# A change to a kernel

A Trainium2 kernel in Tile for eight cores. Each change is traced through the code before it is run; then its result is given, and at the end why.

## The inputs

From the reference program:

~~~python
kernel_name = 'mk_seq_preln_d1_jaxref_r4_49629d'
~~~

The reference program's inputs, by name, type and shape, before any split over the cores:

~~~text
L0_attn_x: bfloat16 [16, 512, 256]
L0_attn_wq: bfloat16 [256, 256]
L0_attn_bq: bfloat16 [256]
L0_attn_wk: bfloat16 [256, 256]
L0_attn_bk: bfloat16 [256]
L0_attn_wv: bfloat16 [256, 256]
L0_attn_bv: bfloat16 [256]
L0_attn_wbeta: bfloat16 [256, 16]
L0_attn_bbeta: bfloat16 [16]
L0_attn_wo: bfloat16 [256, 256]
L0_attn_bo: bfloat16 [256]
L0_attn_w1: bfloat16 [256, 1024]
L0_attn_b1: bfloat16 [1024]
L0_attn_w2: bfloat16 [1024, 256]
L0_attn_b2: bfloat16 [256]
L0_attn_ln1_scale: bfloat16 [256]
L0_attn_ln2_scale: bfloat16 [256]
L0_ffn_weight: bfloat16 [256, 256]
L0_ffn_disha: bfloat16 [64, 256]
~~~

## The kernel

This version passes the check below.

~~~python
import numpy as np
import ml_dtypes
import concourse.bass as bass
import concourse.tile as tile
from concourse import mybir
from concourse.kernels.custom_comms import mesh
BF = mybir.dt.bfloat16
F32 = mybir.dt.float32
I32 = mybir.dt.int32
AF = mybir.ActivationFunctionType
OP = mybir.AluOpType
AX = mybir.AxisListType
P = 128
MAGIC = float(0x5F3759DF)
LAG = 9.0
def input_shard_spec():
    return {"L0_attn_x": (("core_a", "core_b", "hbm"), None, None)}
def _consts():
    p = np.arange(P)
    c = np.zeros((P, 800), np.float32)
    c[:, 0:128] = np.eye(P)
    c[0, 128:256] = 1.0
    t = np.arange(32)
    c[:, 256:288] = (p[:, None] % 32 <= t[None, :]).astype(np.float32)
    c[:, 288:416] = (p[:, None] // 16 == p[None, :] // 16).astype(np.float32)
    tt = np.arange(16)
    c[:, 416:672] = -(tt[None, :] <= tt[:, None]).astype(np.float32).reshape(1, 256)
    c[:, 672:800] = -c[:, 288:416]
    f = np.zeros((P, 2), np.float32)
    f[:, 0] = (p % 32 < 16).astype(np.float32)
    f[:, 1] = (p % 32 >= 16).astype(np.float32)
    return c.astype(ml_dtypes.bfloat16), f
def kernel(tc, ins, outs):
    nc = tc.nc
    out = outs[0]
    x = ins["L0_attn_x"]
    g = {k[3:]: v for k, v in ins.items()}
    cb, cf = _consts()
    cb_d = nc.inline_tensor(cb)
    cf_d = nc.inline_tensor(cf)
    U4, H = 4, 16
    UO = (0, 1, 2, 3)
    NS = U4 * H
    from contextlib import ExitStack, nullcontext
    with ExitStack() as es:
        W = es.enter_context(tc.tile_pool(name="w", bufs=1))
        S = es.enter_context(tc.tile_pool(name="s", bufs=2))
        S1 = es.enter_context(tc.tile_pool(name="s1", bufs=1))
        S4 = es.enter_context(tc.tile_pool(name="s4", bufs=4))
        PB = es.enter_context(tc.tile_pool(name="pb", bufs=7, space=bass.MemoryType.PSUM))
        PZ = es.enter_context(tc.tile_pool(name="pz", bufs=1, space=bass.MemoryType.PSUM))
        def bank(dt=F32, alt=False):
            n = 512 if dt == F32 else 1024
            return PB.tile([P, n], dt, name="tl" if alt else "fr", tag="tl" if alt else "fr", bufs=3 if alt else 4)
        warm = W.tile([P, 1], F32, name="warm")
        nc.vector.memset(warm[:], 0.0)
        nc.scalar.activation(out=warm[:], in_=warm[:], func=AF.Gelu_apprx_tanh)
        mm, tr = nc.tensor.matmul, nc.tensor.transpose
        wz = S.tile([P, 256], BF, name="wz", tag="kj")
        nc.vector.memset(wz[:], 0.0)
        scr = bank()
        for _ in range(34):
            mm(scr[:, 0:256], lhsT=wz[:, 0:128], rhs=wz[:], start=True, stop=True)
        xs = []
        for s in range(2):
            xt = W.tile([P, U4, 256], BF, name=f"x{s}")
            for b in range(2):
                (nc.sync if b == 0 else nc.scalar).dma_start(out=xt[:].rearrange("p (i b) d -> p b i d", b=2)[:, b], in_=x[b, 256 * s:256 * s + 256].rearrange("(i p) d -> p i d", p=P))
            xs.append(xt)
            if s == 0:
                cst = W.tile([P, 800], BF, name="cst")
                nc.sync.dma_start(out=cst[:], in_=cb_d[:])
                wraw = S.tile([P, 2, 784], BF, name="wraw", tag="gt")
                lnb = W.tile([P, 14], BF, name="lnb")
                nc.scalar.dma_start(out=lnb[:, 0:2], in_=g["attn_ln1_scale"].rearrange("(k p) -> p k", p=P))
                for nm, o, n in (("attn_wq", 0, 256), ("attn_wk", 256, 256), ("attn_wv", 512, 256), ("attn_wbeta", 768, 16)):
                    nc.sync.dma_start(out=wraw[:, :, o:o + n], in_=g[nm].rearrange("(k p) n -> p k n", p=P))
        ident = cst[:, 0:128]
        onesrow = cst[:, 128:256]
        cmask = cst[:, 256:288]
        dmask = cst[:, 288:416]
        tmask = cst[:, 416:672]
        dneg = cst[:, 672:800]
        brow = W.tile([P, 528], BF, name="brow")
        brow2 = W.tile([P, 512], BF, name="brow2")
        nc.vector.memset(brow[:].bitcast(F32), 0.0)
        for nm, o, n in (("attn_bk", 0, 256), ("attn_bv", 256, 256), ("attn_bbeta", 512, 16)):
            nc.scalar.dma_start(out=brow[0:1, o:o + n], in_=g[nm].rearrange("(o n) -> o n", o=1))
        nc.scalar.dma_start(out=lnb[:, 12:14], in_=g["attn_bq"].rearrange("(k p) -> p k", p=P))
        csf = W.tile([P, 2], F32, name="csf")
        nc.scalar.dma_start(out=csf[:], in_=cf_d[:])
        nc.scalar.dma_start(out=lnb[:, 2:4], in_=g["attn_ln2_scale"].rearrange("(k p) -> p k", p=P))
        nc.scalar.dma_start(out=lnb[:, 4:12], in_=g["attn_b1"].rearrange("(m p) -> p m", p=P))
        for nm, o in (("attn_bo", 0), ("attn_b2", 256)):
            nc.scalar.dma_start(out=brow2[:, o:o + 256], in_=g[nm].rearrange("(o n) -> o n", o=1).broadcast_to([P, 256]))
        wo = W.tile([P, 2, 256], BF, name="wo")
        nc.sync.dma_start(out=wo[:], in_=g["attn_wo"].rearrange("(k p) n -> p k n", p=P))
        w1 = W.tile([P, 2, 1024], BF, name="w1")
        nc.sync.dma_start(out=w1[:], in_=g["attn_w1"].rearrange("(k p) n -> p k n", p=P))
        w2 = W.tile([P, 8, 256], BF, name="w2")
        nc.sync.dma_start(out=w2[:], in_=g["attn_w2"].rearrange("(k p) n -> p k n", p=P))
        wf = W.tile([P, 2, 256], BF, name="wf")
        nc.sync.dma_start(out=wf[:], in_=g["ffn_weight"].rearrange("(k p) n -> p k n", p=P))
        dsh = W.tile([P, 256], BF, name="dsh")
        nc.sync.dma_start(out=dsh[0:64, :], in_=g["ffn_disha"][:, :])
        nc.sync.dma_start(out=dsh[64:128, :], in_=g["ffn_disha"][:, :])
        lnf = W.tile([P, 14], F32, name="lnf")
        nc.vector.tensor_copy(out=lnf[:, 0:2], in_=lnb[:, 0:2])
        wqkv = W.tile([P, 2, 784], BF, name="wqkv")
        perm = lambda t_, o: t_[:, o:o + 16]
        for k in range(2):
            nc.scalar.activation(out=wqkv[:, k, 0:768], in_=wraw[:, k, 0:768], func=AF.Copy, scale=lnf[:, k:k + 1])
            nc.scalar.activation(out=wqkv[:, k, 768:784].rearrange("p (j g q) -> p g j q", j=4, g=2), in_=wraw[:, k, 768:784].rearrange("p (g j q) -> p g j q", g=2, j=4), func=AF.Copy, scale=lnf[:, k:k + 1])
        bbs = W.tile([P, 16], BF, name="bbs")
        nc.vector.tensor_copy(out=bbs[:].rearrange("p (j g q) -> p g j q", j=4, g=2), in_=brow[:, 512:528].rearrange("p (g j q) -> p g j q", g=2, j=4))
        nc.vector.tensor_copy(out=lnf[:, 2:14], in_=lnb[:, 2:14])
        Tbd = W.tile([P, NS, 128], BF, name="Tbd")
        Gbd = W.tile([P, NS, 128], BF, name="Gbd")
        Pbs = [W.tile([P, NS, 128], BF, name=f"Pb{s}") for s in range(2)]
        for t_ in (Gbd, Tbd, Pbs[0], Pbs[1]):
            nc.gpsimd.memset(t_[:].rearrange("p n t -> p (n t)").bitcast(F32), 0.0)
        def rsqrt(xin, n, tag, iters=2):
            y = S.tile([P, n], F32, name="rs_y" + tag)
            t = S.tile([P, n], F32, name="rs_t" + tag)
            nc.vector.tensor_scalar(out=y[:].bitcast(I32), in0=xin.bitcast(I32), scalar1=-0.5, scalar2=MAGIC, op0=OP.mult, op1=OP.add)
            for _ in range(iters):
                nc.vector.tensor_tensor(out=t[:], in0=xin, in1=y[:], op=OP.mult)
                nc.vector.scalar_tensor_tensor(out=t[:], in0=t[:], scalar=-0.5, in1=y[:], op0=OP.mult, op1=OP.mult)
                nc.vector.scalar_tensor_tensor(out=y[:], in0=t[:], scalar=1.5, in1=y[:], op0=OP.add, op1=OP.mult)
            return y
        state = {}
        pz = PZ.tile([P, 64], F32, name="pz")
        hinst = [None]
        def front(s):
            mv = S.tile([P, U4, 2], F32, name="mv")
            with (tc.issue_after(hinst[0].ins) if s else nullcontext()):
                for u in range(U4):
                    st = S4.tile([P, 6], F32, name="st")
                    nc.vector.bn_stats(out=st[:], in_=xs[s][:, u, :])
                    nc.vector.bn_aggr(out=mv[:, u, :], in_=st[:])
            ve = S.tile([P, 2, U4], F32, name="ve")
            nc.vector.tensor_scalar(out=ve[:, 0, :], in0=mv[:, :, 1], scalar1=1e-5, scalar2=None, op0=OP.add)
            nc.vector.tensor_scalar(out=ve[:, 1, :], in0=mv[:, :, 1], scalar1=1.0 + 1e-6, scalar2=1e-11, op0=OP.mult, op1=OP.add)
            rs2 = rsqrt(ve[:].rearrange("p a u -> p (a u)"), 2 * U4, "a")
            rstd, rc = rs2[:, 0:U4], rs2[:, U4:2 * U4]
            x1 = W.tile([P, U4, 256], BF, name=f"x1_{s}")
            h = S1.tile([P, U4, 256], BF, name="h")
            for u in range(U4):
                hinst[0] = nc.vector.tensor_scalar(out=h[:, u, :], in0=xs[s][:, u, :], scalar1=mv[:, u, 0:1], scalar2=rc[:, u:u + 1], op0=OP.subtract, op1=OP.mult)
            yield 0
            hT = S1.tile([P, 2, 512], BF, name="hT")
            for k in range(2):
                pt = bank(BF, k == 1)
                for u in range(U4):
                    tr(pt[:, u * 128:(u + 1) * 128], h[:, u, k * 128:(k + 1) * 128], ident)
                nc.scalar.copy(out=hT[:, k, :], in_=pt[:, 0:512])
            yield 2
            KV = W.tile([P, U4, 2, 256], BF, name=f"KV{s}")
            ss = S.tile([P, U4, H], F32, name="ss")
            for u in range(U4):
                p1 = bank(F32, u % 2 == 1)
                for k in range(2):
                    mm(p1[:], lhsT=hT[:, k, u * 128:(u + 1) * 128], rhs=wqkv[:, k, 256:768], start=(k == 0), stop=False)
                mm(p1[:], lhsT=onesrow, rhs=brow[:, 0:512], start=False, stop=True)
                nc.scalar.copy(out=KV[:, u, :, :].rearrange("p a e -> p (a e)"), in_=p1[:])
                ksq = S.tile([P, 256], BF, name="ksq", tag="kj")
                nc.scalar.activation(out=ksq[:], in_=p1[:, 0:256], func=AF.Square)
                nc.vector.tensor_reduce(out=ss[:, u, :], in_=ksq[:].rearrange("p (h e) -> p h e", e=16), axis=AX.X, op=OP.add)
            yield 6
            KQT = W.tile([P, 2, 2, 512], BF, name=f"KQT{s}")
            for gi in range(2):
                pq = bank()
                for k in range(2):
                    mm(pq[:], lhsT=wqkv[:, k, gi * 128:(gi + 1) * 128], rhs=hT[:, k, :], start=(k == 0), stop=(k == 1))
                nc.scalar.activation(out=KQT[:, gi, 1, :], in_=pq[:], func=AF.Identity, bias=lnf[:, 12 + gi:13 + gi])
            pbt = bank()
            for u in range(U4):
                sl = slice(u * 16, u * 16 + 16)
                for k in range(2):
                    mm(pbt[:, sl], lhsT=hT[:, k, u * 128:(u + 1) * 128], rhs=wqkv[:, k, 768:784], start=(k == 0), stop=False)
                mm(pbt[:, sl], lhsT=onesrow, rhs=bbs[:], start=False, stop=True)
            bt = S.tile([P, NS], F32, name="bt")
            nc.scalar.activation(out=bt[:], in_=pbt[:, 0:64], func=AF.Tanh, scale=0.5)
            beta = S.tile([P, NS], BF, name="beta")
            nc.vector.tensor_scalar(out=beta[:], in0=bt[:], scalar1=0.5, scalar2=0.5, op0=OP.mult, op1=OP.add)
            ssf = ss[:].rearrange("p u h -> p (u h)")
            yk = rsqrt(ssf, NS, "k")
            nk = S.tile([P, U4, H], F32, name="nk")
            nkf = nk[:].rearrange("p u h -> p (u h)")
            nc.vector.tensor_tensor(out=nkf, in0=ssf, in1=yk[:], op=OP.mult)
            nc.vector.tensor_scalar(out=nkf, in0=nkf, scalar1=1e-6, scalar2=None, op0=OP.add)
            nc.vector.reciprocal(out=nkf, in_=nkf)
            for u in range(U4):
                kv_ = KV[:, u, 0, :].rearrange("p (h e) -> p h e", e=16)
                nc.vector.tensor_tensor(out=kv_, in0=kv_, in1=nk[:, u, :].unsqueeze(2).broadcast_to([P, H, 16]), op=OP.mult)
            yield 12
            KTm = S1.tile([P, 2, 2, 512], BF, name="KTm")
            pt = bank(BF)
            for gi in range(2):
                for u in range(U4):
                    tr(pt[:, gi * 512 + u * 128:gi * 512 + (u + 1) * 128], KV[:, u, 0, gi * 128:(gi + 1) * 128], ident)
            nc.scalar.copy(out=KQT[:, :, 0, :], in_=pt[:].rearrange("p (g n) -> p g n", g=2))
            for q in range(2):
                nc.vector.tensor_scalar(out=KTm[:, q, :, :], in0=KQT[:, :, 0, :], scalar1=csf[:, q:q + 1], scalar2=None, op0=OP.mult)
            yield 15
            GP = S.tile([P, NS, 2, 32], BF, name="GP")
            for up in range(2):
                gb = [bank() for _ in range(4)]
                yield 15 + 3 * up
                for u2 in range(2):
                    u = up * 2 + u2
                    for gq in range(4):
                        gi, q = gq // 2, gq % 2
                        for r in range(4):
                            tk = slice(u * 128 + 32 * r, u * 128 + 32 * r + 32)
                            for j in range(4):
                                sl = slice(32 * j, 32 * j + 32)
                                mm(gb[j][32 * r:32 * r + 32, (u2 * 4 + gq) * 64:(u2 * 4 + gq + 1) * 64].rearrange("p (a t) -> p a t", a=2),
                                                 lhsT=KTm[sl, q, gi, tk], rhs=KQT[sl, gi, :, tk], start=True, stop=True)
                for j in range(4):
                    dst = GP[:].rearrange("p (u j m) a t -> p u j (m a t)", u=4, j=4)[:, 2 * up:2 * up + 2, j, :]
                    nc.scalar.copy(out=dst, in_=gb[j][:].rearrange("p (u n) -> p u n", u=2))
                praw = GP[:, 32 * up:32 * up + 32, 1, :]
                nc.vector.tensor_tensor(out=praw, in0=praw, in1=cmask.unsqueeze(1).broadcast_to([P, 32, 32]), op=OP.mult)
            for r in range(4):
                nc.sync.dma_start(out=Pbs[s][32 * r:32 * r + 32, :, 32 * r:32 * r + 32], in_=GP[32 * r:32 * r + 32, :, 1, :])
            yield 22
            for u in range(U4):
                nc.gpsimd.tensor_scalar(out=x1[:, u, :], in0=xs[s][:, u, :], scalar1=mv[:, u, 0:1], scalar2=rstd[:, u:u + 1], op0=OP.subtract, op1=OP.mult)
                nc.gpsimd.tensor_tensor(out=x1[:, u, :], in0=x1[:, u, :], in1=brow2[:, 0:256], op=OP.add)
                nc.gpsimd.tensor_tensor(out=xs[s][:, u, :], in0=xs[s][:, u, :], in1=brow2[:, 256:512], op=OP.add)
            bl_p = bank(BF)
            for hf in range(2):
                sl = slice(64 * hf, 64 * hf + 64)
                tr(bl_p[sl, 0:64], beta[sl, :], cst[sl, 64 * hf:64 * hf + 64])
            nbl = S.tile([P, 4, 16], BF, name="nbl")
            nc.vector.tensor_scalar(out=nbl[:].rearrange("p u t -> p (u t)"), in0=bl_p[:, 0:64], scalar1=-1.0, scalar2=None, op0=OP.mult)
            BM = S1.tile([P, 16, 4, 16], BF, name="BM")
            for u in range(4):
                nc.gpsimd.tensor_tensor(out=BM[:, :, u, :], in0=tmask.rearrange("p (t j) -> p t j", t=16), in1=nbl[:, u, :].unsqueeze(1).broadcast_to([P, 16, 16]), op=OP.mult)
            AL = S1.tile([P, 16, 16, 4], BF, name="AL")
            for par in range(2):
                gl = bank(BF, par == 1)
                for t in range(16):
                    for hf in range(2):
                        sl = slice(64 * hf, 64 * hf + 64)
                        tr(gl[sl, t * 64:(t + 1) * 64], GP[sl, :, 0, par * 16 + t], cst[sl, 64 * hf:64 * hf + 64])
                glv = gl[:].rearrange("p (t c q s) -> p c t q s", t=16, c=2, q=2)
                for c2 in range(2):
                    nc.vector.tensor_tensor(out=AL[:, :, :, c2 * 2 + par], in0=glv[:, c2, :, par, :], in1=nbl[:, c2 * 2 + par, :].unsqueeze(2).broadcast_to([P, 16, 16]), op=OP.mult)
            nc.gpsimd.memset(AL[:].rearrange("p t s u -> p (t s) u")[:, 0:256:17, :], 1.0)
            yield 27
            for t in range(1, 15):
                n = 15 - t
                tmp = S.tile([P, 56 * 4], BF, name="tmp")
                tv = tmp[:, 0:n * t * 4].rearrange("p (s j u) -> p s j u", s=n, j=t)
                nc.vector.tensor_tensor(out=tv, in0=AL[:, t + 1:16, t, :].unsqueeze(2).broadcast_to([P, n, t, 4]), in1=AL[:, t, 0:t, :].unsqueeze(1).broadcast_to([P, n, t, 4]), op=OP.mult)
                nc.vector.tensor_tensor(out=AL[:, t + 1:16, 0:t, :], in0=AL[:, t + 1:16, 0:t, :], in1=tv, op=OP.add)
            yield 37
            TL = S1.tile([P, 16, 4, 16], BF, name="TL")
            nc.vector.tensor_tensor(out=TL[:], in0=AL[:].rearrange("p t s u -> p t u s"), in1=BM[:], op=OP.mult)
            tp = bank(BF, True)
            for t in range(16):
                for hf in range(2):
                    sl = slice(64 * hf, 64 * hf + 64)
                    tr(tp[sl, t * 64:(t + 1) * 64], TL[sl, t, :, :].rearrange("p u s -> p (u s)"), cst[sl, 64 * hf:64 * hf + 64])
            Tc = S1.tile([P, NS, 2, 16], BF, name="Tc")
            tpv = tp[:].rearrange("p (t n) -> p n t", t=16)
            nc.scalar.activation(out=Tc[:, :, 0, :], in_=tpv, func=AF.Copy, scale=csf[:, 0:1])
            nc.vector.tensor_scalar(out=Tc[:, :, 1, :], in0=tpv, scalar1=csf[:, 1:2], scalar2=None, op0=OP.mult)
            if s == 1:
                yield "X0"
            for r in range(4):
                nc.sync.dma_start(out=Gbd[32 * r:32 * r + 16, :, 32 * r + 16:32 * r + 32], in_=GP[32 * r:32 * r + 16, :, 0, 16:32])
            for r, eng in ((2, nc.scalar.copy), (0, nc.vector.tensor_copy), (3, nc.gpsimd.tensor_copy), (1, nc.vector.tensor_copy)):
                eng(out=Tbd[32 * r:32 * r + 32, :, 32 * r:32 * r + 32], in_=Tc[32 * r:32 * r + 32, :, :, :].rearrange("p n q t -> p n (q t)"))
            yield 42
            Xf = S.tile([P, U4, 2, 256], BF, name="Xf")
            hslot = lambda hh: (hh % 8) // 2 * 4 + hh // 8 * 2 + hh % 2
            cv = lambda t_, hh: t_.rearrange("p (a e) -> p a e", a=2)[:, :, hh * 16:(hh + 1) * 16]
            fl = lambda t_: t_.rearrange("p a e -> p (a e)")
            X0 = S1.tile([P, U4, 2, 256], BF, name="X0", tag="Tc")
            B1 = S1.tile([P, U4, 2, 256], BF, name="B1", tag="KTm")
            def apply(M, src, evac):
                for u in UO:
                    pa = bank(F32, u % 2 == 1)
                    for hh in range(H):
                        mm(cv(pa[:], hh), lhsT=M[:, u * 16 + hslot(hh), :], rhs=src[:, u, :, hh * 16:(hh + 1) * 16], start=True, stop=True)
                    evac(u, pa)
            apply(Tbd, KV, lambda u, pa: nc.scalar.mul(out=fl(X0[:, u]), in_=pa[:], mul=-1.0))
            yield 44
            for u in UO:
                pa = bank(F32, u % 2 == 1)
                mm(pa[:], lhsT=ident, rhs=fl(KV[:, u]), start=True, stop=False)
                for hh in range(H):
                    mm(cv(pa[:], hh), lhsT=Gbd[:, u * 16 + hslot(hh), :], rhs=X0[:, u, :, hh * 16:(hh + 1) * 16], start=False, stop=(hh == H - 1))
                (nc.vector.tensor_copy if u % 2 else nc.scalar.copy)(out=fl(B1[:, u]), in_=pa[:])
            yield 46
            apply(Tbd, B1, lambda u, pa: nc.scalar.copy(out=fl(Xf[:, u]), in_=pa[:]))
            done[f"X{s}"] = 1
            yield 49
            WTn = S.tile([P, 2, 512], BF, name="WTn")
            pt = bank(BF)
            for gi in range(2):
                for u in range(U4):
                    tr(pt[:, gi * 512 + u * 128:gi * 512 + (u + 1) * 128], Xf[:, u, 0, gi * 128:(gi + 1) * 128], ident)
            nc.scalar.mul(out=WTn[:].rearrange("p g n -> p (g n)"), in_=pt[:], mul=-1.0)
            yield 50
            if s == 1:
                yield "scan0"
            Fb = S1.tile([P, 2, 4, 4, 128], BF, name="Fb")
            Dc = S1.tile([P, 8, 4, 16], BF, name="Dc")
            def trans_op(i2):
                fb = [bank() for _ in range(4)]
                for bg in range(4):
                    u, gi = i2 * 2 + bg // 2, bg % 2
                    gs = slice(gi * 128, gi * 128 + 128)
                    for r in range(4):
                        qs = slice(32 * r, 32 * r + 32)
                        mm(fb[r][:, bg * 128:(bg + 1) * 128], lhsT=Xf[qs, u, 0, gs], rhs=KV[qs, u, 0, gs], start=True, stop=True)
                for r in range(4):
                    nc.vector.tensor_tensor(out=Fb[:, i2, r, :, :], in0=fb[r][:].rearrange("p (m n) -> p m n", m=4), in1=dneg.unsqueeze(1).broadcast_to([P, 4, 128]), op=OP.mult)
            trans_op(0)
            yield 51
            db = [bank() for _ in range(4)]
            for i2 in range(2):
                for bg in range(4):
                    u, gi = i2 * 2 + bg // 2, bg % 2
                    for j in range(4):
                        hs = slice(gi * 128 + 32 * j, gi * 128 + 32 * j + 32)
                        o = i2 * 128 + bg * 32
                        for r in range(4):
                            qs = slice(32 * r, 32 * r + 32)
                            mm(db[r][32 * j:32 * j + 32, o:o + 32], lhsT=KV[qs, u, 0, hs], rhs=Xf[qs, u, 1, hs], start=True, stop=True)
            for r in range(4):
                dv = db[r][:, 0:256].rearrange("p (m e) -> p m e", e=32)
                dt_ = S1.tile([P, 8, 16], F32, name="dt")
                nc.scalar.activation(out=dt_[:], in_=dv[:, :, 0:16], func=AF.Copy, scale=csf[:, 0:1])
                nc.vector.scalar_tensor_tensor(out=Dc[:, 2 * r:2 * r + 2].rearrange("p i m e -> p (i m) e"), in0=dv[:, :, 16:32], scalar=csf[:, 1:2], in1=dt_[:], op0=OP.mult, op1=OP.add)
            yield 53
            trans_op(1)
            yield 55
            state[s] = dict(x1=x1, KV=KV, KQT=KQT, Xf=Xf, WTn=WTn, Dc=Dc, Fb=Fb)
        Zall = W.tile([P, 17, 64], BF, name="Zall")
        nc.gpsimd.memset(Zall[:, 0, :], 0.0)
        def scan(s):
            Dc, Fb = state[s]["Dc"], state[s]["Fb"]
            for cc in range(8):
                c, i2 = 8 * s + cc, cc // 4
                slot = cc % 4 * 2 + i2
                if cc % 4 == 0:
                    Zw = state[s, i2] = S.tile([P, 4, 4, 8, 16], BF, name="Zw")
                if c < 15:
                    mm(pz[:], lhsT=ident, rhs=Dc[:, slot, :, :].rearrange("p m e -> p (m e)"), start=(c == 0), stop=True, skip_group_check=True)
                    if c:
                        for bg in range(4):
                            mm(pz[:, bg * 16:(bg + 1) * 16], lhsT=Fb[:, i2, cc % 4, bg, :], rhs=Zall[:, c, bg * 16:(bg + 1) * 16], start=False, stop=True, skip_group_check=True)
                    nc.vector.tensor_copy(out=Zall[:, c + 1, :], in_=pz[:])
                if c:
                    (nc.gpsimd if cc % 2 else nc.vector).tensor_tensor(out=Zw[:, cc % 4], in0=Zall[:, c, :].rearrange("p (m e) -> p m e", e=16).unsqueeze(2).broadcast_to([P, 4, 8, 16]),
                                                                       in1=dmask.rearrange("p (h e) -> p h e", e=16).unsqueeze(1).broadcast_to([P, 4, 8, 16]), op=OP.mult)
                if cc % 4 == 3:
                    done[f"Z{s}{i2}"] = 1
                yield 56 + 0.8 * cc
            done[f"scan{s}"] = 1
        hslot_ = lambda hh: (hh % 8) // 2 * 4 + hh // 8 * 2 + hh % 2
        def tail(s, i2):
            yield f"Z{s}{i2}"
            st = state[s]
            Xf, WTn, KQT, x1, Zw = st["Xf"], st["WTn"], st["KQT"], st["x1"], state[s, i2]
            f2 = lambda t_: t_.rearrange("p b e -> p (b e)")
            us = [2 * i2, 2 * i2 + 1]
            z0 = s == 0 and i2 == 0
            rs_ = range(1, 4) if z0 else range(4)
            zs = lambda r, b, gi: Zw[:, r, b * 2 + gi, :, :].rearrange("p h e -> p (h e)")
            pu = bank(F32, s == 0)
            Uc = S.tile([P, 2, 256], BF, name="Uc")
            for b, u in enumerate(us):
                for gi in range(2):
                    o = b * 256 + gi * 128
                    for r in rs_:
                        mm(pu[32 * r:32 * r + 32, o:o + 128], lhsT=WTn[:, gi, u * 128 + 32 * r:u * 128 + 32 * r + 32], rhs=zs(r, b, gi), start=True, stop=True, skip_group_check=True)
            puv = pu[:].rearrange("p (b e) -> p b e", b=2)
            if z0:
                nc.scalar.copy(out=Uc[0:32], in_=Xf[0:32, us[0]:us[1] + 1, 1, :])
                for r in rs_:
                    q_ = slice(32 * r, 32 * r + 32)
                    nc.vector.tensor_tensor(out=Uc[q_], in0=puv[q_], in1=Xf[q_, us[0]:us[1] + 1, 1, :], op=OP.add)
            else:
                nc.vector.tensor_tensor(out=Uc[:], in0=puv, in1=Xf[:, us[0]:us[1] + 1, 1, :], op=OP.add)
            yield 2
            po = bank(F32, s == 0)
            def intra(st0):
                for b, u in enumerate(us):
                    for hh in range(H):
                        mm(po[:, b * 256 + hh * 16:b * 256 + (hh + 1) * 16], lhsT=Pbs[s][:, u * 16 + hslot_(hh), :], rhs=Uc[:, b, hh * 16:(hh + 1) * 16], start=(st0 and b == 0 and hh == 0), stop=True, skip_group_check=True)
            if z0:
                intra(True)
            for b, u in enumerate(us):
                for gi in range(2):
                    o = b * 256 + gi * 128
                    for r in rs_:
                        mm(po[32 * r:32 * r + 32, o:o + 128], lhsT=KQT[:, gi, 1, u * 128 + 32 * r:u * 128 + 32 * r + 32], rhs=zs(r, b, gi), start=(not z0 and b == 0 and gi == 0), stop=True, skip_group_check=True)
            if not z0:
                intra(False)
            ob = S.tile([P, 2, 256], BF, name="ob")
            nc.scalar.copy(out=f2(ob[:]), in_=po[:])
            yield 4
            def transposed(src, name, eng):
                pt = bank(BF, s == 0)
                for k in range(2):
                    for b in range(2):
                        tr(pt[:, (k * 2 + b) * 128:(k * 2 + b + 1) * 128], src[:, b, k * 128:(k + 1) * 128], ident)
                t_ = S.tile([P, 2, 256], BF, name=name)
                eng(out=f2(t_[:]), in_=pt[:, 0:512])
                return t_
            oT = transposed(ob, "oT", nc.scalar.copy)
            yield 5.5
            pa = bank(F32, s == 0)
            for b, u in enumerate(us):
                o = b * 256
                for k in range(2):
                    mm(pa[:, o:o + 256], lhsT=oT[:, k, b * 128:(b + 1) * 128], rhs=wo[:, k, :], start=(k == 0), stop=(k == 1))
            ab = S.tile([P, 2, 256], BF, name="ab", bufs=3)
            nc.vector.tensor_tensor(out=f2(ab[:]), in0=pa[:], in1=f2(x1[:, us[0]:us[1] + 1, :]), op=OP.add)
            sa = S.tile([P, 2], F32, name="sa")
            for b in range(2):
                junk = S.tile([P, 256], BF, name="junk", tag="kj")
                nc.scalar.activation(out=junk[:], in_=ab[:, b, :], func=AF.Square, accum_out=sa[:, b:b + 1])
            abx = S1.tile([P, 2, 256], BF, name="abx")
            nc.gpsimd.tensor_tensor(out=f2(abx[:]), in0=f2(ab[:]), in1=f2(xs[s][:, us[0]:us[1] + 1, :]), op=OP.add)
            nc.vector.tensor_scalar(out=sa[:], in0=sa[:], scalar1=1.0 / 256, scalar2=1e-6, op0=OP.mult, op1=OP.add)
            ra = rsqrt(sa[:], 2, "c")
            h2 = S.tile([P, 2, 256], BF, name="h2")
            for b in range(2):
                nc.vector.tensor_scalar(out=h2[:, b, :], in0=ab[:, b, :], scalar1=ra[:, b:b + 1], scalar2=None, op0=OP.mult)
            yield 9
            h2T = transposed(h2, "h2T", nc.scalar.copy)
            gt = S.tile([P, 8, 256], BF, name="gt", tag="gt")
            for m in range(8):
                yield 10.5 + 0.6 * m
                if m % 2 == 0:
                    pm = bank(F32, s == 0)
                o = m % 2 * 256
                for k in range(2):
                    mm(pm[:, o:o + 256], lhsT=w1[:, k, m * 128:(m + 1) * 128], rhs=h2T[:, k, :], start=(k == 0), stop=(k == 1))
                nc.scalar.activation(out=gt[:, m, :], in_=pm[:, o:o + 256], func=AF.Gelu_apprx_tanh, bias=lnf[:, 4 + m:5 + m])
            yield 16
            px = bank(F32, s == 0)
            x2 = S.tile([P, 2, 256], BF, name="x2")
            mv = S.tile([P, 2, 2], F32, name="mv2")
            for b, u in enumerate(us):
                o = slice(b * 256, b * 256 + 256)
                for m in range(8):
                    mm(px[:, o], lhsT=gt[:, m, b * 128:(b + 1) * 128], rhs=w2[:, m, :], start=(m == 0), stop=(m == 7))
            nc.vector.tensor_tensor(out=f2(x2[:]), in0=px[:], in1=f2(abx[:]), op=OP.add)
            for b in range(2):
                st6 = S4.tile([P, 6], F32, name="st6")
                nc.vector.bn_stats(out=st6[:], in_=x2[:, b, :])
                nc.vector.bn_aggr(out=mv[:, b, :], in_=st6[:])
            v2 = S.tile([P, 2], F32, name="v2")
            nc.vector.tensor_scalar(out=v2[:], in0=mv[:, :, 1], scalar1=1e-5, scalar2=None, op0=OP.add)
            rs = rsqrt(v2[:], 2, "d")
            h3 = S.tile([P, 2, 256], BF, name="h3")
            for b in range(2):
                nc.vector.tensor_scalar(out=h3[:, b, :], in0=x2[:, b, :], scalar1=mv[:, b, 0:1], scalar2=rs[:, b:b + 1], op0=OP.subtract, op1=OP.mult)
            yield 20
            h3T = transposed(h3, "h3T", nc.scalar.copy)
            yield 22
            pf = bank(F32, s == 0)
            for b in range(2):
                o = slice(b * 256, b * 256 + 256)
                for k in range(2):
                    mm(pf[:, o], lhsT=h3T[:, k, b * 128:(b + 1) * 128], rhs=wts["weff"][:, k, :], start=(k == 0), stop=(k == 1))
            ys = S.tile([P, 2, 256], BF, name="ys")
            nc.vector.tensor_tensor(out=f2(ys[:]), in0=pf[:], in1=f2(x2[:]), op=OP.add)
            yield 24
            every = (Pbs[0] if s == 0 else Tbd)[:, 32 * i2:32 * i2 + 32, :].rearrange("p n t -> p (n t)").rearrange("p (r f) -> p r f", r=8)
            mesh.tile_mesh_allgather_device(tc, every, f2(ys[:]), "R p f -> S p R f", replica_groups=[list(range(8))], stream=f"g{s}{i2}")
            t0 = 256 * s + 128 * i2
            ev = every.rearrange("p r (b d) -> p (r b) d", b=2)
            for hh in range(2):
                nc.sync.dma_start(out=out[8 * hh:8 * hh + 8, t0:t0 + 128, :].rearrange("n p d -> p n d"), in_=ev[:, 8 * hh:8 * hh + 8, :])
        wts = {}
        done = {}
        def weight_prep():
            for k in range(2):
                nc.scalar.activation(out=w1[:, k, :], in_=w1[:, k, :], func=AF.Copy, scale=lnf[:, 2 + k:3 + k])
            wts["weff"] = weff = W.tile([P, 2, 256], BF, name="weff")
            pw = bank(BF)
            for ko in range(2):
                for kd in range(2):
                    tr(pw[:, kd * 256 + ko * 128:kd * 256 + ko * 128 + 128], wf[:, ko, kd * 128:(kd + 1) * 128], ident)
            nc.vector.tensor_tensor(out=weff[:], in0=pw[:, 0:512].rearrange("p (k n) -> p k n", k=2), in1=dsh[:].unsqueeze(1).broadcast_to([P, 2, 256]), op=OP.add)
        def stream(s):
            yield from front(s)
            if s == 0:
                weight_prep()
            yield from scan(s)
        live = [stream(0), stream(1)] + [tail(s, i2) for s in range(2) for i2 in range(2)]
        off = [0.0, LAG] + [0.0] * 4
        clock = list(off)
        need = [None] * 6
        stamp = {}
        while any(live):
            k = min((k for k in range(6) if live[k] and (need[k] is None or need[k] in stamp)), key=lambda k: max(clock[k], stamp.get(need[k], 0.0)))
            if need[k] is not None:
                off[k] += max(0.0, stamp[need[k]] - clock[k])
                clock[k] = max(clock[k], stamp[need[k]])
                need[k] = None
            try:
                v = next(live[k])
                if isinstance(v, str):
                    need[k] = v
                else:
                    clock[k] = off[k] + v
            except StopIteration:
                live[k] = None
            for d in done:
                stamp.setdefault(d, clock[k])
~~~

## The check

Each version is built for the chip and then run in the instruction-level simulator with its race detector on. The run must end, and the outputs must be finite and agree with the reference within bounds. A version can fail by a data race, a semaphore race, a deadlock, NaN or inf, wrong values, a read of memory that it has not written, or a refusal by the build. The simulator fills memory that was never written with NaN and refuses most reads of bytes that still belong to an earlier tile. Tile gives a tile its slot at its first write; tiles of one tag take their slots in the order in which the code first writes them, while other ready work may be reordered; a deadlock over slots is found when the kernel is built.

## Change 1, to the kernel above

~~~diff
--- before.py
+++ after.py
@@ -70,11 +70,11 @@
             if s == 0:
                 cst = W.tile([P, 800], BF, name="cst")
                 nc.sync.dma_start(out=cst[:], in_=cb_d[:])
-                wraw = S.tile([P, 2, 784], BF, name="wraw", tag="gt")
+                wqkv = W.tile([P, 2, 784], BF, name="wqkv")
                 lnb = W.tile([P, 14], BF, name="lnb")
                 nc.scalar.dma_start(out=lnb[:, 0:2], in_=g["attn_ln1_scale"].rearrange("(k p) -> p k", p=P))
                 for nm, o, n in (("attn_wq", 0, 256), ("attn_wk", 256, 256), ("attn_wv", 512, 256), ("attn_wbeta", 768, 16)):
-                    nc.sync.dma_start(out=wraw[:, :, o:o + n], in_=g[nm].rearrange("(k p) n -> p k n", p=P))
+                    nc.sync.dma_start(out=wqkv[:, :, o:o + n], in_=g[nm].rearrange("(k p) n -> p k n", p=P))
         ident = cst[:, 0:128]
         onesrow = cst[:, 128:256]
         cmask = cst[:, 256:288]
@@ -106,11 +106,6 @@
         nc.sync.dma_start(out=dsh[64:128, :], in_=g["ffn_disha"][:, :])
         lnf = W.tile([P, 14], F32, name="lnf")
         nc.vector.tensor_copy(out=lnf[:, 0:2], in_=lnb[:, 0:2])
-        wqkv = W.tile([P, 2, 784], BF, name="wqkv")
-        perm = lambda t_, o: t_[:, o:o + 16]
-        for k in range(2):
-            nc.scalar.activation(out=wqkv[:, k, 0:768], in_=wraw[:, k, 0:768], func=AF.Copy, scale=lnf[:, k:k + 1])
-            nc.scalar.activation(out=wqkv[:, k, 768:784].rearrange("p (j g q) -> p g j q", j=4, g=2), in_=wraw[:, k, 768:784].rearrange("p (g j q) -> p g j q", g=2, j=4), func=AF.Copy, scale=lnf[:, k:k + 1])
         bbs = W.tile([P, 16], BF, name="bbs")
         nc.vector.tensor_copy(out=bbs[:].rearrange("p (j g q) -> p g j q", j=4, g=2), in_=brow[:, 512:528].rearrange("p (g j q) -> p g j q", g=2, j=4))
         nc.vector.tensor_copy(out=lnf[:, 2:14], in_=lnb[:, 2:14])
@@ -153,7 +148,10 @@
                 pt = bank(BF, k == 1)
                 for u in range(U4):
                     tr(pt[:, u * 128:(u + 1) * 128], h[:, u, k * 128:(k + 1) * 128], ident)
-                nc.scalar.copy(out=hT[:, k, :], in_=pt[:, 0:512])
+                if k == 0:
+                    nc.scalar.activation(out=hT[:, k, :], in_=pt[:, 0:512], func=AF.Copy, scale=lnf[:, k:k + 1])
+                else:
+                    nc.vector.tensor_scalar(out=hT[:, k, :], in0=pt[:, 0:512], scalar1=lnf[:, k:k + 1], scalar2=None, op0=OP.mult)
             yield 2
             KV = W.tile([P, U4, 2, 256], BF, name=f"KV{s}")
             ss = S.tile([P, U4, H], F32, name="ss")
@@ -177,7 +175,7 @@
             for u in range(U4):
                 sl = slice(u * 16, u * 16 + 16)
                 for k in range(2):
-                    mm(pbt[:, sl], lhsT=hT[:, k, u * 128:(u + 1) * 128], rhs=wqkv[:, k, 768:784], start=(k == 0), stop=False)
+                    mm(pbt[:, sl].rearrange("p (j g q) -> p j g q", j=4, g=2), lhsT=hT[:, k, u * 128:(u + 1) * 128], rhs=wqkv[:, k, 768:784].rearrange("p (g j q) -> p j g q", g=2, j=4), start=(k == 0), stop=False)
                 mm(pbt[:, sl], lhsT=onesrow, rhs=bbs[:], start=False, stop=True)
             bt = S.tile([P, NS], F32, name="bt")
             nc.scalar.activation(out=bt[:], in_=pbt[:, 0:64], func=AF.Tanh, scale=0.5)
@@ -222,8 +220,13 @@
                     nc.scalar.copy(out=dst, in_=gb[j][:].rearrange("p (u n) -> p u n", u=2))
                 praw = GP[:, 32 * up:32 * up + 32, 1, :]
                 nc.vector.tensor_tensor(out=praw, in0=praw, in1=cmask.unsqueeze(1).broadcast_to([P, 32, 32]), op=OP.mult)
-            for r in range(4):
-                nc.sync.dma_start(out=Pbs[s][32 * r:32 * r + 32, :, 32 * r:32 * r + 32], in_=GP[32 * r:32 * r + 32, :, 1, :])
+            def spread():
+                for r in range(4):
+                    nc.sync.dma_start(out=Gbd[32 * r:32 * r + 16, :, 32 * r + 16:32 * r + 32], in_=GP[32 * r:32 * r + 16, :, 0, 16:32])
+                for r in range(4):
+                    nc.sync.dma_start(out=Pbs[s][32 * r:32 * r + 32, :, 32 * r:32 * r + 32], in_=GP[32 * r:32 * r + 32, :, 1, :])
+            if s == 0:
+                spread()
             yield 22
             for u in range(U4):
                 nc.gpsimd.tensor_scalar(out=x1[:, u, :], in0=xs[s][:, u, :], scalar1=mv[:, u, 0:1], scalar2=rstd[:, u:u + 1], op0=OP.subtract, op1=OP.mult)
@@ -256,7 +259,6 @@
                 tv = tmp[:, 0:n * t * 4].rearrange("p (s j u) -> p s j u", s=n, j=t)
                 nc.vector.tensor_tensor(out=tv, in0=AL[:, t + 1:16, t, :].unsqueeze(2).broadcast_to([P, n, t, 4]), in1=AL[:, t, 0:t, :].unsqueeze(1).broadcast_to([P, n, t, 4]), op=OP.mult)
                 nc.vector.tensor_tensor(out=AL[:, t + 1:16, 0:t, :], in0=AL[:, t + 1:16, 0:t, :], in1=tv, op=OP.add)
-            yield 37
             TL = S1.tile([P, 16, 4, 16], BF, name="TL")
             nc.vector.tensor_tensor(out=TL[:], in0=AL[:].rearrange("p t s u -> p t u s"), in1=BM[:], op=OP.mult)
             tp = bank(BF, True)
@@ -268,10 +270,11 @@
             tpv = tp[:].rearrange("p (t n) -> p n t", t=16)
             nc.scalar.activation(out=Tc[:, :, 0, :], in_=tpv, func=AF.Copy, scale=csf[:, 0:1])
             nc.vector.tensor_scalar(out=Tc[:, :, 1, :], in0=tpv, scalar1=csf[:, 1:2], scalar2=None, op0=OP.mult)
+            yield 37
             if s == 1:
                 yield "X0"
-            for r in range(4):
-                nc.sync.dma_start(out=Gbd[32 * r:32 * r + 16, :, 32 * r + 16:32 * r + 32], in_=GP[32 * r:32 * r + 16, :, 0, 16:32])
+            if s == 1:
+                spread()
             for r, eng in ((2, nc.scalar.copy), (0, nc.vector.tensor_copy), (3, nc.gpsimd.tensor_copy), (1, nc.vector.tensor_copy)):
                 eng(out=Tbd[32 * r:32 * r + 32, :, 32 * r:32 * r + 32], in_=Tc[32 * r:32 * r + 32, :, :, :].rearrange("p n q t -> p n (q t)"))
             yield 42
@@ -406,15 +409,19 @@
             ob = S.tile([P, 2, 256], BF, name="ob")
             nc.scalar.copy(out=f2(ob[:]), in_=po[:])
             yield 4
-            def transposed(src, name, eng):
+            def transposed(src, name, sc=None):
                 pt = bank(BF, s == 0)
                 for k in range(2):
                     for b in range(2):
                         tr(pt[:, (k * 2 + b) * 128:(k * 2 + b + 1) * 128], src[:, b, k * 128:(k + 1) * 128], ident)
                 t_ = S.tile([P, 2, 256], BF, name=name)
-                eng(out=f2(t_[:]), in_=pt[:, 0:512])
+                if sc is None:
+                    nc.scalar.copy(out=f2(t_[:]), in_=pt[:, 0:512])
+                else:
+                    nc.scalar.activation(out=t_[:, 0], in_=pt[:, 0:256], func=AF.Copy, scale=lnf[:, sc:sc + 1])
+                    nc.vector.tensor_scalar(out=t_[:, 1], in0=pt[:, 256:512], scalar1=lnf[:, sc + 1:sc + 2], scalar2=None, op0=OP.mult)
                 return t_
-            oT = transposed(ob, "oT", nc.scalar.copy)
+            oT = transposed(ob, "oT")
             yield 5.5
             pa = bank(F32, s == 0)
             for b, u in enumerate(us):
@@ -435,7 +442,7 @@
             for b in range(2):
                 nc.vector.tensor_scalar(out=h2[:, b, :], in0=ab[:, b, :], scalar1=ra[:, b:b + 1], scalar2=None, op0=OP.mult)
             yield 9
-            h2T = transposed(h2, "h2T", nc.scalar.copy)
+            h2T = transposed(h2, "h2T", 2)
             gt = S.tile([P, 8, 256], BF, name="gt", tag="gt")
             for m in range(8):
                 yield 10.5 + 0.6 * m
@@ -465,7 +472,7 @@
             for b in range(2):
                 nc.vector.tensor_scalar(out=h3[:, b, :], in0=x2[:, b, :], scalar1=mv[:, b, 0:1], scalar2=rs[:, b:b + 1], op0=OP.subtract, op1=OP.mult)
             yield 20
-            h3T = transposed(h3, "h3T", nc.scalar.copy)
+            h3T = transposed(h3, "h3T")
             yield 22
             pf = bank(F32, s == 0)
             for b in range(2):
@@ -484,8 +491,6 @@
         wts = {}
         done = {}
         def weight_prep():
-            for k in range(2):
-                nc.scalar.activation(out=w1[:, k, :], in_=w1[:, k, :], func=AF.Copy, scale=lnf[:, 2 + k:3 + k])
             wts["weff"] = weff = W.tile([P, 2, 256], BF, name="weff")
             pw = bank(BF)
             for ko in range(2):
~~~

### Trace

1. Hunks in the diff's order.
   - (a) `wraw` (pool S, tag "gt") goes; the four weight DMAs write `wqkv` (pool W) directly.
   - (b) The four scaling activations that made `wqkv` go, with `perm`.
   - (c) The `hT` evacuation now multiplies by `lnf[:, k:k+1]`, k=0 on ScalarE, k=1 on VectorE.
   - (d) The `pbt` matmuls permute the beta columns through access patterns.
   - (e) `spread()` issues the Gbd and Pbs DMAs, for s=0 before `yield 22`.
   - (f) `yield 37` moves from before `TL` to after the `Tc` writes.
   - (g) For s=1 `spread()` runs after `yield "X0"`.
   - (h) `transposed` takes `sc`; `h2T` is scaled by `lnf` columns 2 and 3.
   - (i) `weight_prep` no longer scales `w1`.

2. Hunks (a) to (c). Do all users of the weights still see the ln1 scale? q, k, v and beta each contract over `hT[:, k, ...]`, whose partition is feature k*128+p. `lnb[:, 0:2]` is loaded as "(k p) -> p k", so `lnf[p, k]` is that feature's scale. Moving the factor from one operand to the other keeps the product apart from rounding. The biases enter through `onesrow` or `lnf[:, 12+gi]` and were never scaled. The four DMAs cover columns 0-256, 256-512, 512-768 and 768-784, which is all 784. VectorE reads one PSUM input, bf16, and writes SBUF, with a [P,1] F32 scalar in SBUF. The two k values use different banks (tags "fr" and "tl"). This is sound.

3. Hunk (d). Are the orders equal on both sides? The output view `p (j g q) -> p j g q`, sizes 4,2,2, only splits 16 contiguous columns. The rhs view `p (g j q) -> p j g q` walks element g*8+j*2+q. So output column j*4+g*2+q takes weight column g*8+j*2+q, the same permutation that the removed activation performed and that `bbs` still has for the bias. Nothing is wrong here.

4. Hunks (h) and (i). `t_[:, 0]` takes pt columns 0:256, which are k=0 (both b), and `t_[:, 1]` takes 256:512, k=1. `lnf[:, 2]` and `lnf[:, 3]` hold the ln2 scale by the DMA "(k p) -> p k" and the copy `lnf[:, 2:14]`. w1 has no other user than `h2T`. ScalarE and VectorE read the same bank of `pt`; the Trainium skill's PSUM page says such reads collide if simultaneous, but both instructions are ordinary Tile accesses to one tile, whose same-bank pairs on two engines are serialized. No fault.

5. Hunk (e), s=0. Is GP complete when `spread()` is traced? Both `up` passes have copied all of GP and masked the `a=1` half, and the DMAs depend on those writes. Gbd was zeroed by the GpSimd memset, an earlier write to the same tile. The Gbd blocks are read only at `yield 44`'s segment. For s=1, `spread()` is traced after "X0", hence after stream 0's Gbd reads, so the write waits on them. GP has two tiles over two buffers, so a later release blocks nothing.

6. Hunk (f). `yield` values fix the order in which code from two streams is emitted. Which tags does the moved segment first write? `TL`, `tp` (tag "tl"), and `Tc`. Pool S1 has bufs=1, and a later line is `X0 = S1.tile([P, U4, 2, 256], BF, name="X0", tag="Tc")`. Thus Tc and X0 of both streams share one slot: Tc is 64*2*16 = 2048 elements and X0 is 4*2*256 = 2048, the same size. The intended order would be Tc(0), X0(0), Tc(1), X0(1). Does it survive?

7. Running the merge loop. `off = [0.0, LAG]` with LAG 9. Tails first stop on "Z.." needs and stay out until those stamps exist.
   - Stream 0 resumes at clocks 0, 2, 6, 12, 15, 15, 18, 22, 27, then 37, 42, 44, 46.
   - Stream 1 starts at 9 and resumes at 9, 11, 15, 21, 24, 24, 27, 31, then 36, since its `yield 27` gives 9+27.
   - At the point in question stream 0 has run its segment from 27 (AL loop, TL(0), Tc(0)) and sits at 37. Stream 1 sits at 36.
   - `min` picks stream 1: the code emits its AL loop, TL(1), transposes and the two Tc(1) writes, then `yield 37` puts it at 46.
   - Next stream 0 at 37 emits the Tbd copies from Tc(0), reaches 42, and there emits `apply(Tbd, KV, ...)` with the first write of X0(0).

   The code's first-write order of the tag is therefore Tc(0), Tc(1), X0(0), X0(1).

8. Before the change, was it otherwise? `yield 37` stood before TL, so stream 1's Tc writes came at clock 46, after stream 0's segment at 42 had emitted the first writes of X0(0) (a tie at 46 goes to stream 0, the lower index). The swap is new.

9. Is the swapped order only slow, or can it not proceed? Tc(1) needs Tc(0) released. Its readers are the four `eng(out=Tbd[...], in_=Tc[...])` of stream 0, which are emitted later but depend on nothing of stream 1, so other ready work may overtake. That part clears.

   X0(0) then needs Tc(1) released. The readers of Tc(1) are stream 1's Tbd copies, emitted after `yield "X0"`, that is after `done["X0"]`. They overwrite Tbd, one W tile shared by both streams. Stream 0's `apply(Tbd, KV, ...)` and `apply(Tbd, B1, ...)` read that Tbd and are emitted before, so the copies must wait for those reads. `apply(Tbd, B1, ...)` needs B1(0), made by matmuls with `rhs=X0[:, u, :, ...]`, which need X0(0).

   So X0(0) waits for Tc(1)'s release, that for stream 1's Tbd copies, those for stream 0's Xf matmuls, those for B1(0), and B1(0) for X0(0). The cycle is closed.

10. Can anything break the cycle? The slot count is one, and tiles of a tag are first written in code order, so X0(0) cannot take the slot ahead of Tc(1). Tbd has a single copy. Renaming or a second buffer does not appear in the code. The tag "KTm"/B1 was checked too: KTm(1) is first written in the segment at 21 and its last readers are the matmuls traced by 27, so it frees before B1(0) at 44; no loop there.

11. Weighing. The scale moves, the beta permutation and the DMA spread hold. The moved `yield 37` puts Tc(1) ahead of X0(0) in a one-slot tag, and the Tbd dependence makes a cycle that every schedule meets. Slot allocation happens at build, so this is expected before any value is computed: a deadlock over slots.

Verdict before the run: it deadlocks (chance of passing: 3 in 100).

### Result

The version deadlocked.

~~~text
concourse.bass_interp.DeadlockException: Deadlock detected!
Tile X0_1388 (needed by I-1407, InstActivation from kernel.py::293) is waiting for a slot of tag 'Tc' of pool 's1' (bufs=1); all of that tag's slots are held by Tc_1380.
Tile tl_1519 (needed by I-1520, InstMatmult from kernel.py::297) is waiting for a slot of tag 'tl' (without tag= or offset=, a tile's tag is its name) of pool 'pb' (bufs=3); all of that tag's slots are held by tl_1408, tl_1444, tl_1481.
If the tiles on a line above must be live at the same time, raise bufs= for their tag or give some of them another tag.
Core 0, ins I-1464, InstMatmult from kernel.py::299 deadlocked waiting for instruction I-1407, InstActivation from kernel.py::293 to complete in instruction I-1464
Core 0, ins I-1465, InstMatmult from kernel.py::299 deadlocked waiting for instruction I-1407, InstActivation from kernel.py::293 to complete in instruction I-1465
Core 0, ins I-1465, InstMatmult from kernel.py::299 deadlocked waiting for instruction I-1464, InstMatmult from kernel.py::299 to start in instruction I-1465
Core 0, ins I-1466, InstMatmult from kernel.py::299 deadlocked waiting for instruction I-1465, InstMatmult from kernel.py::299 to start in instruction I-1466
Core 0, ins I-1467, InstMatmult from kernel.py::299 deadlocked waiting for instruction I-1466, InstMatmu
~~~

## Trying a fix

Steps 7 to 9 found it: `X0_1388`, needed by I-1407, is X0(0), and `Tc_1380`, which holds the one slot of tag 'Tc', is Tc(1). The moved `yield 37` set this off, so the repair puts X0(0) ahead of Tc(1) again; no further slot is needed.

~~~diff
--- before.py
+++ after.py
@@ -260,4 +260,5 @@
                 nc.vector.tensor_tensor(out=tv, in0=AL[:, t + 1:16, t, :].unsqueeze(2).broadcast_to([P, n, t, 4]), in1=AL[:, t, 0:t, :].unsqueeze(1).broadcast_to([P, n, t, 4]), op=OP.mult)
                 nc.vector.tensor_tensor(out=AL[:, t + 1:16, 0:t, :], in0=AL[:, t + 1:16, 0:t, :], in1=tv, op=OP.add)
+            yield 37
             TL = S1.tile([P, 16, 4, 16], BF, name="TL")
             nc.vector.tensor_tensor(out=TL[:], in0=AL[:].rearrange("p t s u -> p t u s"), in1=BM[:], op=OP.mult)
@@ -271,5 +272,4 @@
             nc.scalar.activation(out=Tc[:, :, 0, :], in_=tpv, func=AF.Copy, scale=csf[:, 0:1])
             nc.vector.tensor_scalar(out=Tc[:, :, 1, :], in0=tpv, scalar1=csf[:, 1:2], scalar2=None, op0=OP.mult)
-            yield 37
             if s == 1:
                 yield "X0"
~~~

Stream 1 again stops at clock 46 before TL(1), while stream 0 emits X0(0) at 42 and wins the tie at 46. The tag's order becomes Tc(0), X0(0), Tc(1), X0(1), as in the passing kernel. The wait on tag 'tl' follows from the blocked evacuations and should go with them. No space is added. The scale moves, the permuted matmul output and the later Pbs DMAs for stream 1 have not yet run to values, a small remaining risk. Chance of passing: 90 in 100.

The patched version passed the check.

The pass confirms the order of first writes as the cause and shows no second fault in the check; the patched version was not run on a chip. The patch cures the fault. It gives up the moved `yield 37` and keeps the rest of the change, no hunk of which was tested alone. A tag of its own for `X0` is another place to mend, at 4096 more bytes per partition, but whether that fits is untested.

## Why change 1 failed

The deciding rule is given under "The check": tiles of one tag are first written in the order in which the code writes them. With bufs=1, a tile of the tag that comes earlier in that order must be released before the next one can be written. Before the change, `yield 37` stood before `TL`, so the clocks put stream 1's `Tc` writes after stream 0's first write of `X0`.

On a chip. The build stops while the instructions are being ordered, so no program exists and nothing reaches a chip.

The trace in hindsight. Step 9 decided it by closing the cycle, and step 7's clocks, 36 against 37, gave the swapped order; both hold. The holds of steps 2 to 5 on the scale moves, the beta permutation and the `spread()` DMAs are supported by the patched version, which keeps all of them and passes, though no run tested one of them alone.

To carry over. When a `yield` moves in clock-merged generators, replay the clocks and list the first writes of each tag that has more tiles than slots. Then check that no tile of that tag is needed to release the earlier tiles whose slot it waits for.
